# A change to a kernel

A Trainium2 kernel in Tile for eight cores. Each change is traced through the code before it is run; then its result is given, and at the end why.

## The reference

~~~python
import numpy as np
import jax
import jax.numpy as jnp
def _softmax(x, axis=-1):
    return jax.nn.softmax(x, axis=axis)
def _gelu(x):
    return jax.nn.gelu(x, approximate=True)
def _silu(x):
    return jax.nn.silu(x)
def _sigmoid(x):
    return jax.nn.sigmoid(x)
def _layernorm(x, axis=-1, eps=1e-05):
    m = jnp.mean(x, axis=axis, keepdims=True)
    v = jnp.var(x, axis=axis, keepdims=True)
    return (x - m) / jnp.sqrt(v + eps)
def _scatter_add(tgt, idx, src, axis=0):
    return tgt.at[idx].add(src)
def _segment_sum(src, seg, n):
    return jax.ops.segment_sum(src, seg, n)
kernel_name = 'mk_sandwich_d1_jaxref_r8_29403e'
def setup_float32(seed: int=0):
    np.random.seed(seed)
    _w = jnp.asarray
    def _L0_attn_setup():
        import jax, jax.numpy as jnp
        import numpy as np
        import math
        B, L, D, H = (32, 64, 512, 32)
        HD = D // H
        key = jax.random.key(0)
        ks = jax.random.split(key, 9)
        s = 1.0 / math.sqrt(D)
        return {'x': jax.random.normal(ks[0], (B, L, D), jnp.float32), 'Wq': jax.random.normal(ks[1], (D, D), jnp.float32) * s, 'bq': jax.random.normal(ks[2], (D,), jnp.float32) * s, 'Wk': jax.random.normal(ks[3], (D, D), jnp.float32) * s, 'bk': jax.random.normal(ks[4], (D,), jnp.float32) * s, 'Wv': jax.random.normal(ks[5], (D, D), jnp.float32) * s, 'bv': jax.random.normal(ks[6], (D,), jnp.float32) * s, 'Wo': jax.random.normal(ks[7], (D, D), jnp.float32) * s, 'bo': jax.random.normal(ks[8], (D,), jnp.float32) * s}
    _L0_attn_in = _L0_attn_setup()
    def _L0_ffn_setup():
        import jax, jax.numpy as jnp
        import numpy as np
        THRESH_FACTOR = 0.7
        def _bitlinear(x, w, scale):
            w_abs = jnp.abs(w)
            thr = jnp.mean(w_abs) * THRESH_FACTOR
            wq = jnp.sign(w) * (w_abs > thr).astype(w.dtype)
            w_scaled = wq * scale
            return jnp.einsum('bsd,od->bso', x, w_scaled)
        key = jax.random.key(0)
        k1, k2, k3, k4 = jax.random.split(key, 4)
        dim, hidden = (512, 2048)
        x = jax.random.normal(k1, (2, 256, dim), dtype=jnp.float32)
        gate_w = jax.random.normal(k2, (hidden, dim), dtype=jnp.float32) / np.sqrt(dim)
        up_w = jax.random.normal(k3, (hidden, dim), dtype=jnp.float32) / np.sqrt(dim)
        down_w = jax.random.normal(k4, (dim, hidden), dtype=jnp.float32) / np.sqrt(hidden)
        return {'x': x, 'gate_w': gate_w, 'gate_scale': jnp.ones((hidden, 1), jnp.float32), 'up_w': up_w, 'up_scale': jnp.ones((hidden, 1), jnp.float32), 'down_w': down_w, 'down_scale': jnp.ones((dim, 1), jnp.float32)}
    _L0_ffn_in = _L0_ffn_setup()
    _d = {'L0_attn_x': _L0_attn_in['x'], 'L0_attn_Wq': _L0_attn_in['Wq'], 'L0_attn_bq': _L0_attn_in['bq'], 'L0_attn_Wk': _L0_attn_in['Wk'], 'L0_attn_bk': _L0_attn_in['bk'], 'L0_attn_Wv': _L0_attn_in['Wv'], 'L0_attn_bv': _L0_attn_in['bv'], 'L0_attn_Wo': _L0_attn_in['Wo'], 'L0_attn_bo': _L0_attn_in['bo'], 'L0_ffn_gate_w': _L0_ffn_in['gate_w'], 'L0_ffn_gate_scale': _L0_ffn_in['gate_scale'], 'L0_ffn_up_w': _L0_ffn_in['up_w'], 'L0_ffn_up_scale': _L0_ffn_in['up_scale'], 'L0_ffn_down_w': _L0_ffn_in['down_w'], 'L0_ffn_down_scale': _L0_ffn_in['down_scale']}
    _x0 = _d['L0_attn_x']
    _d['L0_attn_x'] = jax.random.normal(jax.random.fold_in(jax.random.key(0), 1), (2, 512, 512), dtype=_x0.dtype)
    del _x0
    return _d
def reference_float32(L0_attn_x, L0_attn_Wq, L0_attn_bq, L0_attn_Wk, L0_attn_bk, L0_attn_Wv, L0_attn_bv, L0_attn_Wo, L0_attn_bo, L0_ffn_gate_w, L0_ffn_gate_scale, L0_ffn_up_w, L0_ffn_up_scale, L0_ffn_down_w, L0_ffn_down_scale):
    def _L0_attn_ref(x, Wq, bq, Wk, bk, Wv, bv, Wo, bo):
        import jax, jax.numpy as jnp
        import numpy as np
        import math
        B, L, D, H = (32, 64, 512, 32)
        HD = D // H
        b, l, d = x.shape
        h, hd = (H, HD)
        q = (x @ Wq.T + bq).reshape(b, l, h, hd).transpose(0, 2, 1, 3)
        k = (x @ Wk.T + bk).reshape(b, l, h, hd).transpose(0, 2, 1, 3)
        v = (x @ Wv.T + bv).reshape(b, l, h, hd).transpose(0, 2, 1, 3)
        scores = jnp.einsum('bhqd,bhkd->bhqk', q, k) / math.sqrt(hd)
        causal = jnp.tril(jnp.ones((l, l), bool))
        scores = jnp.where(causal, scores, -jnp.inf)
        att = jax.nn.softmax(scores, axis=-1)
        out = jnp.einsum('bhqk,bhkd->bhqd', att, v)
        out = out.transpose(0, 2, 1, 3).reshape(b, l, d)
        return out @ Wo.T + bo
    def _L0_ffn_ref(x, gate_w, gate_scale, up_w, up_scale, down_w, down_scale):
        import jax, jax.numpy as jnp
        import numpy as np
        THRESH_FACTOR = 0.7
        def _bitlinear(x, w, scale):
            w_abs = jnp.abs(w)
            thr = jnp.mean(w_abs) * THRESH_FACTOR
            wq = jnp.sign(w) * (w_abs > thr).astype(w.dtype)
            w_scaled = wq * scale
            return jnp.einsum('bsd,od->bso', x, w_scaled)
        gate = _bitlinear(x, gate_w, gate_scale)
        up = _bitlinear(x, up_w, up_scale)
        hidden = jax.nn.silu(gate) * up
        out = _bitlinear(hidden, down_w, down_scale)
        return out
    x = L0_attn_x
    x = x + _layernorm(_L0_attn_ref(_layernorm(x, axis=-1), L0_attn_Wq, L0_attn_bq, L0_attn_Wk, L0_attn_bk, L0_attn_Wv, L0_attn_bv, L0_attn_Wo, L0_attn_bo), axis=-1)
    x = x + _layernorm(_L0_ffn_ref(_layernorm(x, axis=-1), L0_ffn_gate_w, L0_ffn_gate_scale, L0_ffn_up_w, L0_ffn_up_scale, L0_ffn_down_w, L0_ffn_down_scale), axis=-1)
    return x
_drawn_inputs = setup_float32
def setup_float32(seed=0):
    import zlib
    import numpy as np
    out = dict(_drawn_inputs(seed))
    spreads = {'L0_ffn_gate_scale': (1.0, 0.2),
     'L0_ffn_up_scale': (1.0, 0.2),
     'L0_ffn_down_scale': (1.0, 0.2)}
    factors = {}
    for name, (base, spread) in spreads.items():
        noise = np.random.default_rng([zlib.crc32(name.encode()), seed]).standard_normal(out[name].shape)
        drawn = base * np.exp(spread * noise) if base else spread * noise
        out[name] = jnp.asarray(drawn.astype(out[name].dtype))
    for name, factor in factors.items():
        out[name] = (out[name] * factor).astype(out[name].dtype)
    return out
def setup_inputs():
    return {k: jnp.asarray(v).astype(jnp.bfloat16) for k, v in setup_float32(0).items()}
def reference(**inputs):
    out = reference_float32(**{k: v.astype(jnp.float32) for k, v in inputs.items()})
    return jax.tree.map(lambda v: v.astype(jnp.bfloat16), out)
~~~

## The kernel

This version passes the check below. Parts that the changes do not touch are left out, as marked.

~~~python
import concourse.bass as bass
from concourse import mybir
from concourse.replica_groups import CoreAddress, get_dma_mask_from_physical, logical_to_physical_core_id
BF = mybir.dt.bfloat16
F32 = mybir.dt.float32
I32 = mybir.dt.int32
ET = mybir.EngineType
ALU = mybir.AluOpType
ACTF = mybir.ActivationFunctionType
AX = mybir.AxisListType
RG = [list(range(8))]
ALL = ("core_a", "core_b", "hbm")
HG = ("core_b", "hbm")
BIG = -1.0e30
SAFE = 75.0
def input_shard_spec():
    return {
        "L0_attn_x": (None, ALL, None),
        "L0_attn_Wq": (HG, None), "L0_attn_bq": (HG,),
        "L0_attn_Wk": (HG, None), "L0_attn_bk": (HG,),
        "L0_attn_Wv": (HG, None), "L0_attn_bv": (HG,),
        "L0_attn_Wo": (ALL, None),
        "L0_ffn_gate_w": (ALL, None),
        "L0_ffn_up_w": (ALL, None), "L0_ffn_up_scale": (ALL, None),
        "L0_ffn_down_w": (None, ALL),
    }
def kernel(tc, ins, outs):
    nc = tc.nc
    out = outs[0]
    V, A, T, G, S = nc.vector, nc.scalar, nc.tensor, nc.gpsimd, nc.sync
    with (
        tc.sbuf_pool(name="const", bufs=1) as cp,
        tc.sbuf_pool(name="sb", bufs=1) as sb,
        tc.sbuf_pool(name="work", bufs=2) as wk,
        tc.psum_pool(name="ps_s", bufs=2) as ps_s,
        tc.psum_pool(name="ps_o", bufs=1) as ps_o,
        tc.psum_pool(name="ps_m", bufs=2) as ps_m,
    ):
        man = tc.manual_schedule(engines={ET.Pool, ET.SP, ET.PE, ET.Activation, ET.DVE})
        man.__enter__()
        x = sb.tile([128, 512], BF, name="x")
        S.dma_start(out=x[:], in_=ins["L0_attn_x"].rearrange("b t d -> (b t) d"))
        A.preload_act_table_set("natural_log_exp_and_others")
        wqkv = sb.tile([128, 3, 512], BF, name="wqkv")
        for i, n in enumerate(("Wk", "Wq", "Wv")):
            S.dma_start(out=wqkv[:, i, :], in_=ins["L0_attn_" + n][:, :])
        gw = sb.tile([128, 2, 512], BF, name="gw")
        S.dma_start(out=gw[:], in_=ins["L0_ffn_gate_w"].rearrange("(t p) d -> p t d", p=128))
        uw = sb.tile([128, 2, 512], BF, name="uw")
        S.dma_start(out=uw[:], in_=ins["L0_ffn_up_w"].rearrange("(t p) d -> p t d", p=128))
        dw = sb.tile([128, 4, 256], BF, name="dw")
        S.dma_start(out=dw[:], in_=ins["L0_ffn_down_w"].rearrange("(t p) d -> p t d", p=128))
        vecs = cp.tile([128, 1], BF, name="vecs")
        with nc.allow_non_contiguous_dma("small vector"):
            S.dma_start(out=vecs[:, 0:1], in_=ins["L0_attn_bq"].rearrange("(p o) -> p o", o=1))
        bvr = cp.tile([1, 4, 128], BF, name="bvr")
        S.dma_start(out=bvr[:], in_=ins["L0_attn_bv"].rearrange("(o r d) -> o r d", o=1, r=1).broadcast_to([1, 4, 128]))
        wo = sb.tile([64, 512], BF, name="wo")
        S.dma_start(out=wo[:], in_=ins["L0_attn_Wo"][:, :])
        gsr = cp.tile([16, 128], BF, name="gsr")
        S.dma_start(out=gsr[:], in_=ins["L0_ffn_gate_scale"].rearrange("(r p) o -> r (p o)", p=128))
        usb = cp.tile([128, 2], BF, name="usb")
        with nc.allow_non_contiguous_dma("small vector"):
            S.dma_start(out=usb[:], in_=ins["L0_ffn_up_scale"].rearrange("(t p) o -> p (t o)", p=128))
        scd = cp.tile([128, 512], BF, name="scd")
        S.dma_start(out=scd[:], in_=ins["L0_ffn_down_scale"].rearrange("h o -> (o h)").partition_broadcast(128))
        bor = cp.tile([1, 512], BF, name="bor")
        S.dma_start(out=bor[:], in_=ins["L0_attn_bo"].rearrange("(o d) -> o d", o=1))
        xh = []
        for h in range(2):
            t = sb.tile([128, 256], BF, name="xh%d" % h)
# ... lines 72 to 75 left out
        idn = cp.tile([128, 128], BF, name="idn")
# ... lines 77 to 79 left out
        maskq = cp.tile([128, 128], BF, name="maskq")
# ... lines 81 to 83 left out
        maskk = cp.tile([128, 128], BF, name="maskk")
# ... lines 85 to 87 left out
        fold = cp.tile([128, 128], F32, name="fold")
        epst = cp.tile([128, 1], F32, name="epst")
        V.memset(epst[:], 1e-5)
        zero = cp.tile([128, 1], F32, name="zero")
        V.memset(zero[:], 0.0)
        onef = cp.tile([64, 128], F32, name="onef")
        G.memset(onef[:], 1.0)
        nhalf = cp.tile([128, 1], F32, name="nhalf")
        V.memset(nhalf[:], -0.5)
        onesf = cp.tile([128, 128], F32, name="onesf")
        V.memset(onesf[:], 1.0 / (2048 * 512))
        ones = cp.tile([128, 128], BF, name="ones")
        V.memset(ones[:], 1.0)
        sl = sb.tile([128, 2, 2, 256], BF, name="sl")
        V.memset(sl[:], 0.0)
        dpat = cp.tile([128, 2, 32], BF, name="dpat")
        V.memset(dpat[:], 0.0)
        for a in range(2):
            V.memset(dpat[:, a, 16 * a:16 * a + 16], 1.0)
        vz = sb.tile([128, 4, 4, 2, 32], BF, name="vz")
        V.memset(vz[:], 0.0)
        xg = sb.tile([128, 4, 8, 64], BF, name="xg")
        ms_all = sb.tile([128, 8, 3], F32, name="ms_all")
        og = [sb.tile([128, 8, 32], BF, name="og%d" % h) for h in range(2)]
        wgu = [[sb.tile([128, 8, 4, 128], BF, name="wgu%d%d" % (t, g)) for g in range(2)] for t in range(2)]
        wdn = [sb.tile([128, 8, 512], BF, name="wdn%d" % t) for t in range(2)]
        wot = sb.tile([128, 8, 4, 64], BF, name="wot")
        fin = [sb.tile([128, 8, 256], BF, name="fin%d" % h) for h in range(2)]
# ... lines 116 to 120 left out
        def gather(dst, src):
            n = dst
            nd = len(src.shape) - 1
            ax = " ".join("abc"[:nd])
            s = sem.pop()
            if nd > 1:
                dst = dst.rearrange("p r %s -> p r (%s)" % (ax, ax))
                src = src.rearrange("p %s -> p (%s)" % (ax, ax))
            cc.remote_dma_broadcast_einops(dst, src, remote_sem=s, repeat="R p f -> S p R f")
            cc.wait_inc(s, 16, acquire=[n])
        dm = cp.tile([128, 2, 8, 64], BF, name="dm")
# ... lines 132 to 137 left out
        def residual_moments():
            for h in range(2):
                m = sb.tile([128, 1], F32, name="mvx%d" % h)
                for b in range(2):
                    for d in range(2):
                        r = 64 * d + 32 * b
                        G.tensor_copy(out=m[r:r + 32, :], in_=mv1[64 * b + 32 * h:64 * b + 32 * h + 32, 0:1])
                mvx.append(m)
        def residual(h):
            c = sb.tile([128, 256], F32, name="xc%d" % h)
            G.tensor_scalar(out=c[:], in0=xh[h][:], scalar1=mvx[h][:], scalar2=None, op0=ALU.subtract)
            xc.append(c)
        def stats(src, nm):
            st = wk.tile([src.shape[0], 6], F32, name=nm + "st")
            V.bn_stats(out=st[:], in_=src)
            mv = sb.tile([src.shape[0], 2], F32, name=nm + "mv")
            V.bn_aggr(out=mv[:], in_=st[:])
            return mv
        mv = stats(x[:], "l1")
        pm = cp.tile([128, 2], F32, name="pm")
        V.reduce_sum(out=pm[:], in_=idn[:].rearrange("p (j a d) -> p a j d", j=4, a=2), axis=AX.XY)
        pmq = cp.tile([128, 2], F32, name="pmq")
        V.tensor_scalar(out=pmq[:], in0=pm[:], scalar1=0.25, scalar2=None, op0=ALU.mult)
        hself = cp.tile([128, 8], F32, name="hself")
        V.reduce_sum(out=hself[:], in_=idn[:].rearrange("p (h d) -> p h d", h=8), axis=AX.X)
        hsel = cp.tile([128, 8], BF, name="hsel")
        V.tensor_copy(out=hsel[:], in_=hself[:])
        for d in range(2):
            G.tensor_tensor(out=fold[:, 64 * d:64 * d + 64], in0=idn[:, 0:64], in1=idn[:, 64:128], op=ALU.add)
        lnv = wk.tile([128, 1], F32, name="lnv")
        A.activation(out=lnv[:], in_=mv[:, 1:2], func=ACTF.Ln, bias=epst[:])
        rs1 = wk.tile([128, 1], F32, name="rs1")
        A.activation(out=rs1[:], in_=lnv[:], func=ACTF.Exp, scale=-0.5)
        xn = sb.tile([128, 512], BF, name="xn")
        V.tensor_scalar(out=xn[:], in0=x[:], scalar1=mv[:, 0:1], scalar2=rs1[:], op0=ALU.subtract, op1=ALU.mult)
        wT = sb.tile([128, 3, 4, 128], BF, name="wT")
        def w_transpose(i, cpy):
            tq = ps_m.tile([128, 4, 128], BF, name="tq", tag="m")
            for k in range(4):
                T.transpose(tq[:, k, :], wqkv[:, i, 128 * k:128 * k + 128], idn[:])
            cpy(out=wT[:, i, :, :], in_=tq[:])
        def warm(n, w=512):
            wm = ps_m.tile([128, 512], F32, name="wm", tag="m")
            for _ in range(n):
                T.matmul(wm[:, 0:w], lhsT=idn[:], rhs=wT[:, 0].rearrange("p k c -> p (k c)")[:, 0:w],
                         start=True, stop=True)
        w_transpose(0, A.copy)
        xnt = sb.tile([128, 8, 4, 64], BF, name="xnt")
        tps = [ps_s.tile([128, 3 if i == 0 else 1, 128], BF, name="tp%d" % i, tag="s") for i in range(2)]
# ... lines 187 to 197 left out
        msum = sb.tile([128, 3], F32, name="msum")
        for i, w in enumerate((gw, uw)):
            junk = wk.tile([128, 1024], BF, name="junk")
            A.activation(out=junk[:], in_=w[:].rearrange("p a b -> p (a b)"), func=ACTF.Abs,
                         accum_out=msum[:, i:i + 1])
        V.tensor_reduce(out=msum[:, 2:3], in_=dw[:].rearrange("p a b -> p (a b)"), axis=AX.X, op=ALU.add,
                        apply_absolute_value=True)
        gather(ms_all[:], msum[:])
        w_transpose(1, A.copy)
        w_transpose(2, V.tensor_copy)
        raw = [sb.tile([128, 2, 4, 128], BF, name="raw%d" % t) for t in range(3)]
        def raw_gu(t, cpy):
            tr = ps_s.tile([128, 2, 4, 128], BF, name="tr", tag="s")
            for g, w in enumerate((gw, uw)):
                for k in range(4):
                    T.transpose(tr[:, g, k, :], w[:, t, 128 * k:128 * k + 128], idn[:])
            cpy(out=raw[t][:], in_=tr[:])
        raw_gu(0, V.tensor_copy)
        raw_gu(1, V.tensor_copy)
        wot_s = sb.tile([128, 4, 64], BF, name="wot_s")
        tw = ps_m.tile([128, 4, 64], BF, name="tw", tag="m")
        for k in range(4):
            T.transpose(tw[:, k, :], wo[:, 128 * k:128 * k + 128], idn[0:64, 0:64])
        A.copy(out=wot_s[:], in_=tw[:])
        trd = ps_o.tile([128, 2, 4, 128], BF, name="trd", tag="po1")
# ... lines 223 to 225 left out
        A.copy(out=raw[2][:], in_=trd[:])
        gather(wot[:], wot_s[:])
        residual(0)
        bqf = cp.tile([128, 1], F32, name="bqf")
        V.tensor_copy(out=bqf[:], in_=vecs[:])
        bqm = cp.tile([128, 1], F32, name="bqm")
        V.tensor_tensor(out=bqm[:], in0=bqf[:], in1=pmq[:, 1:2], op=ALU.mult)
        usf = cp.tile([128, 2], F32, name="usf")
        V.tensor_copy(out=usf[:], in_=usb[:])
        pms = ps_s.tile([128, 24], F32, name="pms", tag="s")
        T.matmul(pms[:], lhsT=onesf[:], rhs=ms_all[:].rearrange("p r c -> p (r c)"), start=True, stop=True)
        tg = ps_m.tile([128, 16], BF, name="tg", tag="m")
        T.transpose(tg[:], gsr[:], idn[0:16, 0:16])
        gsc = cp.tile([128, 16], F32, name="gsc")
        A.copy(out=gsc[:], in_=tg[:])
        mean = sb.tile([128, 3], F32, name="mean")
        V.reduce_sum(out=mean[:], in_=pms[:].rearrange("p (r c) -> p c r", r=8), axis=AX.X)
        thr = sb.tile([128, 2, 3], F32, name="thr")
# ... lines 244 to 246 left out
        def ternary_ops(t, i):
            dst = sb.tile([128, 512], BF, name="tern%d%d" % (t, i))
            src = (raw[t][:, i] if i < 2 else raw[2][:, t]).rearrange("p k c -> p (k c)")
            gt = sb.tile([128, 512], BF, name="gt%d%d" % (t, i))
            lt = sb.tile([128, 512], BF, name="lt%d%d" % (t, i))
# ... lines 252 to 265 left out
        qz = sb.tile([128, 2, 512], BF, name="qz")
        kT = sb.tile([128, 512], BF, name="kT")
        sq = sb.tile([128, 2, 512], BF, name="sq")
        sk = sb.tile([128, 512], BF, name="sk")
        pk = [ps_o.tile([128, 256], F32, name="pk%d" % i, tag="po%d" % i) for i in range(2)]
        pq = [ps_m.tile([128, 256], F32, name="pq%d" % i, tag="m") for i in range(2)]
        def k_proj(i):
            for k in range(4):
                T.matmul(pk[i][:], lhsT=wT[:, 0, k, :], rhs=xg[:, k, 4 * i:4 * i + 4, :].rearrange("p r t -> p (r t)"),
                         start=(k == 0), stop=(k == 3))
        def q_proj(i):
            for k in range(4):
                T.matmul(pq[i][:], lhsT=wT[:, 1, k, :],
                         rhs=xg[:, k, :, 32 * i:32 * i + 32], start=(k == 0), stop=(k == 3))
        def q_evac(i, a):
            V.tensor_scalar(out=qz[:, a, 256 * i:256 * i + 256], in0=pq[i][:], scalar1=bqf[:],
                            scalar2=pmq[:, a:a + 1], op0=ALU.add, op1=ALU.mult)
# ... lines 283 to 286 left out
        A.copy(out=kT[:, 0:256], in_=pk[0][:])
        A.activation(out=qz[:, 1, 0:256], in_=pq[0][:], func=ACTF.Identity, scale=pmq[:, 1:2], bias=bqm[:])
        ops00[1]()
        ops00[2]()
        gather(wgu[0][0][:].rearrange("p r k c -> p r (k c)"), w_c00[:])
        V.tensor_copy(out=kT[:, 256:512], in_=pk[1][:])
        G.tensor_tensor(out=sk[:], in0=kT[:], in1=kT[:], op=ALU.mult)
        def segs(u):
            if u < 2:
                return [(u, 0, 0), (u, 1, 256)]
            return [(a, kb, 256 * a + 128 * (kb - 2)) for a in range(2) for kb in (2, 3)]
        po = [None, None]
        units = [(h, jp, u) for h in range(2) for jp in range(2) for u in range(3)]
        sps, pts = {}, {}
        def s_unit(i):
            h, jp, u = units[i]
            ps = ps_s.tile([128, 2, 512], F32, name="ps", tag="s")
            for (a, kb, o) in segs(u):
                n = 256 - 64 * kb
                for jj in range(2):
                    g = slice(32 * (2 * jp + jj), 32 * (2 * jp + jj) + 32)
                    T.matmul(ps[:, jj, o:o + n], lhsT=kT[g, 128 * kb:128 * kb + 128],
                             rhs=qz[g, a, 256 * h + 64 * kb:256 * h + 256], start=True, stop=True,
                             tile_position=(g.start, 0))
            sps[i] = ps
        def e_unit(i):
            h, jp, u = units[i]
            ps = sps.pop(i)
            pt = wk.tile([128, 2, 512], BF, name="pt", bufs=8)
            if u < 2:
                A.activation(out=pt[:, :, 0:448], in_=ps[:, :, 0:448], func=ACTF.Exp)
            else:
                A.activation(out=pt[:].rearrange("p j (g c) -> p j g c", c=256)[:, :, :, 0:192],
                             in_=ps[:].rearrange("p j (g c) -> p j g c", c=256)[:, :, :, 0:192], func=ACTF.Exp)
            pts[i] = pt
        def d_unit(i):
            h, jp, u = units[i]
            pt = pts[i]
            if u < 2:
                blk = pt[:].rearrange("p j (g c) -> p (j g) c", c=256)[:, :, 0:64]
            else:
                blk = pt[:].rearrange("p j (g c) -> p (j g) c", c=128)[:, :, 0:64]
            (G if u < 2 else V).tensor_tensor(out=blk, in0=blk, in1=dm[:, h, 0:blk.shape[1], :], op=ALU.mult)
        def pv_unit(i):
            h, jp, u = units[i]
            pt = pts.pop(i)
            if jp == 0 and u == 0:
                po[h] = ps_o.tile([128, 2, 256], F32, name="po%d" % h)
                if h == 1:
                    T.matmul(po[h][:].rearrange("p a q -> p (a q)"), lhsT=idn[:],
                             rhs=sl[:, h].rearrange("p a q -> p (a q)"), start=True, stop=False,
                             skip_group_check=True)
            for (a, kb, o) in segs(u):
                n = 256 - 64 * kb
                for jj in range(2):
                    last = (u == 2 and a == 1 and kb == 3)
                    first = (h == 0 and u == 0 and kb == 0)
                    c0 = 64 * jp + 32 * jj
                    c1 = 64 * (1 - jp) + 32 * jj
                    T.matmul(po[h][c0:c0 + 32, 0, 64 * kb:256], lhsT=vz[:, kb, 2 * jp + jj, a, :],
                             rhs=pt[:, jj, o:o + n], start=first, stop=last, tile_position=(0, c0),
                             skip_group_check=True)
                    T.matmul(po[h][c1:c1 + 32, 1, 64 * kb:256], lhsT=dpat[:, a, :],
                             rhs=pt[:, jj, o:o + n], start=first, stop=last, tile_position=(0, c1),
                             skip_group_check=True)
        recs, ots = [None, None], [None, None]
        def recips(h):
            lnd = wk.tile([128, 256], F32, name="lnd")
            A.activation(out=lnd[:], in_=po[h][:, 1, :], func=ACTF.Ln)
            recs[h] = wk.tile([128, 256], F32, name="rec")
            A.activation(out=recs[h][:], in_=lnd[:], func=ACTF.Exp, scale=-1.0)
            ots[h] = sb.tile([128, 256], BF, name="ot%d" % h)
        def quotients(h, i):
            r0, r1 = 64 * i, 64 * (1 - i)
            V.tensor_tensor(out=ots[h][r0:r0 + 64, :], in0=po[h][r0:r0 + 64, 0, :], in1=recs[h][r1:r1 + 64, :],
                            op=ALU.mult)
        def send(h):
            s = sem.pop()
            cc.remote_dma_broadcast_einops(og[h][:], ots[h][:].rearrange("p (s t) -> p s t", s=8), remote_sem=s,
                                           rearrange="R p S f -> S p R f")
            cc.wait_inc(s, 16, acquire=[og[h][:]])
        def proj_mm(h, ks, pp=None):
            if pp is None:
                pp = ps_o.tile([128, 512], F32, name="pp%d" % h, tag="po%d" % h)
            for k in ks:
                for d in range(2):
                    for b in range(2):
                        r = 64 * d + 32 * b
                        if k < 0:
                            lhsT, rhs = ones[0:1, 0:32], bor[:, 256 * d:256 * d + 256]
                        else:
                            lhsT, rhs = og[h][:, 4 * b + k, :], wot[:, 4 * d:4 * d + 4, k, :]
                        T.matmul(pp[r:r + 32, 0:256], lhsT=lhsT, rhs=rhs, start=(k < 0), stop=(k == 3),
                                 tile_position=(0, r), skip_group_check=True)
            return pp
        def rsqrt(out_, in_, act, scale=1.0):
            if act:
                l = wk.tile([128, 1], F32, name="lnr")
                A.activation(out=l[:], in_=in_, func=ACTF.Ln, bias=epst[:], scale=scale)
                A.activation(out=out_, in_=l[:], func=ACTF.Exp, scale=-0.5)
                return
            v = wk.tile([128, 1], F32, name="veps")
            V.tensor_scalar(out=v[:], in0=in_, scalar1=scale, scalar2=1e-5, op0=ALU.mult, op1=ALU.add)
            G.tensor_tensor(out=out_, in0=v[:], in1=nhalf[:], op=ALU.pow)
        def moments(pp, nm):
            st = sb.tile([128, 2, 6], F32, name=nm + "st")
            V.bn_stats(out=st[:, 0, :], in_=pp[:, 0:256])
            for i in range(2):
                V.tensor_copy(out=st[64 * i:64 * i + 64, 1, :], in_=st[64 - 64 * i:128 - 64 * i, 0, :])
            mm = sb.tile([128, 2], F32, name=nm + "mm")
            V.bn_aggr(out=mm[:], in_=st[:])
            return mm
        class Norm:
            def __init__(self, h, act):
                self.h, self.act = h, act
            def moments(self):
                self.mm = moments(pp[self.h], "l2%d" % self.h)
            def scale2(self):
                self.rs2 = sb.tile([128, 1], F32, name="rs2%d" % self.h)
                rsqrt(self.rs2[:], self.mm[:, 1:2], self.act)
            def centre(self):
                h = self.h
                self.pc = sb.tile([128, 256], F32, name="pc%d" % h)
                V.tensor_scalar(out=self.pc[:], in0=pp[h][:, 0:256], scalar1=self.mm[:, 0:1], scalar2=None,
                                op0=ALU.subtract)
            def x1(self, out_, res):
                V.scalar_tensor_tensor(out=out_, in0=self.pc[:], scalar=self.rs2[:], in1=res, op0=ALU.mult,
                                       op1=ALU.add)
            def raw(self):
                h = self.h
                self.xr = sb.tile([128, 256], BF, name="xr%d" % h)
                self.x1(self.xr[:], xc[h][:])
            def square(self):
                h = self.h
                self.ssq = sb.tile([128, 1], F32, name="ssq%d" % h)
                junk = wk.tile([128, 256], BF, name="sqj")
                A.activation(out=junk[:], in_=self.xr[:], func=ACTF.Square, accum_out=self.ssq[:])
            def scale3(self):
                h = self.h
                sm = pp[h][:, 320:321]
                T.matmul(sm, lhsT=fold[:], rhs=self.ssq[:], start=True, stop=True, skip_group_check=True)
                self.rs3 = sb.tile([128, 1], F32, name="rs3%d" % h)
                rsqrt(self.rs3[:], sm, self.act, 1.0 / 512)
            def transpose(self):
                h = self.h
                self.t2 = ps_m.tile([128, 2, 128], BF, name="t2", tag="m")
                for k in range(2):
                    T.transpose(self.t2[:, k, :], self.xr[:, 128 * k:128 * k + 128], idn[:])
            def spread(self):
                h = self.h
                self.xT = sb.tile([128, 4, 64], BF, name="xT%d" % h)
                V.tensor_copy(out=self.xT[:].rearrange("p (d k) t -> p d k t", d=2),
                              in_=self.t2[:].rearrange("p k (d t) -> p d k t", d=2))
            def diagonal(self):
                h = self.h
                self.dg = sb.tile([64, 64], F32, name="dg%d" % h)
                V.tensor_scalar(out=self.dg[:], in0=idn[0:64, 0:64], scalar1=self.rs3[0:64, :], scalar2=None,
                                op0=ALU.mult)
            def row(self):
                h = self.h
                bc = pp[h][:, 256:320]
                T.matmul(bc, lhsT=onef[:], rhs=self.dg[:], start=True, stop=True, skip_group_check=True)
                self.bcs = sb.tile([128, 64], F32, name="bcs%d" % h)
                V.tensor_copy(out=self.bcs[:], in_=bc)
                self.xTs = sb.tile([128, 4, 64], BF, name="xTs%d" % h)
                V.tensor_tensor(out=self.xTs[:], in0=self.xT[:],
                                in1=self.bcs[:].unsqueeze(1).broadcast_to([128, 4, 64]), op=ALU.mult)
            def wide(self):
                x1w = sb.tile([128, 256], F32, name="x1w%d" % self.h)
                self.x1(x1w[:], xh[self.h][:])
                return x1w
        hid = [sb.tile([128, 16, 64], BF, name="hid%d" % h) for h in range(2)]
        SLOT = ("ssmss", "msmss")
        SUB = ((0, 4), (4, 4), (8, 4), (12, 2), (14, 2))
        def up_mm(h, xT, u, between=lambda: None):
            m0, n = SUB[u]
            tag = SLOT[h][u]
            pg = (ps_m if tag == "m" else ps_s).tile([128, 2, 256], F32, name="pg", tag=tag)
            for g in range(2):
                for i in range(n):
                    t, r = (m0 + i) // 8, (m0 + i) % 8
                    for k in range(4):
                        T.matmul(pg[:, g, 64 * i:64 * i + 64], lhsT=wgu[t][g][:, r, k, :],
                                 rhs=xT[:, k, :], start=(k == 0), stop=(k == 3))
                if g == 0:
                    between()
            return pg
        def up_raw(h, pg, bcs, u=0):
            m0 = SUB[u][0]
            bc = bcs[:].unsqueeze(1).broadcast_to([128, 4, 64])
            gu = [wk.tile([128, 4, 64], F32, name="gu%d" % g) for g in range(2)]
            for g in range(2):
                V.tensor_tensor(out=gu[g][:], in0=pg[:, g, :].rearrange("p (i t) -> p i t", i=4), in1=bc, op=ALU.mult)
            sg = wk.tile([128, 4, 64], F32, name="sgr")
            for i in range(4):
                m = 2 * ((m0 + i) % 8) + (m0 + i) // 8
                A.activation(out=sg[:, i, :], in_=gu[0][:, i, :], func=ACTF.Silu, scale=gsc[:, m:m + 1])
            G.tensor_tensor(out=hid[h][:, m0:m0 + 4, :], in0=gu[1][:], in1=sg[:], op=ALU.mult)
        def up_act(h, pg, u):
            m0, n = SUB[u]
            sg = wk.tile([128, 256], F32, name="sg")
            for i in range(n):
                m = 2 * ((m0 + i) % 8) + (m0 + i) // 8
                A.activation(out=sg[:, 64 * i:64 * i + 64], in_=pg[:, 0, 64 * i:64 * i + 64], func=ACTF.Silu,
                             scale=gsc[:, m:m + 1])
            V.tensor_tensor(out=hid[h][:, m0:m0 + n, :].rearrange("p a b -> p (a b)"),
                            in0=pg[:, 1, 0:64 * n], in1=sg[:, 0:64 * n], op=ALU.mult)
        def down_mm(h):
            pd = ps_m.tile([128, 512], F32, name="pd", tag="m")
            for m in range(16):
                for d in range(2):
                    T.matmul(pd[64 * d:64 * d + 64, 0:256], lhsT=hid[h][:, m, :],
                             rhs=wdn[m // 8][:, m % 8, 256 * d:256 * d + 256],
                             start=(m == 0), stop=(m == 15), tile_position=(0, 64 * d), skip_group_check=True)
            return pd
        def finish(h, pd, x1w, mm, rs):
            y = wk.tile([128, 256], F32, name="y")
            V.tensor_scalar(out=y[:], in0=pd[:, 0:256], scalar1=mm[:, 0:1], scalar2=None, op0=ALU.subtract)
            yo = sb.tile([128, 256], BF, name="yo%d" % h)
            V.scalar_tensor_tensor(out=yo[:], in0=y[:], scalar=rs[:], in1=x1w[:], op0=ALU.mult, op1=ALU.add)
            return yo
        def store(h, eng):
            for d in range(2):
                for b in range(2):
                    eng.dma_start(
                        out=out[b].rearrange("(r h t) (e f) -> e h t r f", h=2, t=32, e=2)[d, h],
                        in_=fin[h][64 * d + 32 * b:64 * d + 32 * b + 32, :, :])
        s_unit(0)
        e_unit(0)
        V.tensor_tensor(out=sq[:, :, 0:256], in0=qz[:, :, 0:256], in1=qz[:, :, 0:256], op=ALU.mult)
# ... lines 517 to 519 left out
        pv = ps_o.tile([128, 4, 128], F32, name="pv", tag="po0")
        T.matmul(pv[:].rearrange("p t c -> p (t c)"), lhsT=ones[0:1, :], rhs=bvr[:].rearrange("p r d -> p (r d)"),
                 start=True, stop=False, skip_group_check=True)
        def v_proj(t):
            for k in range(4):
                T.matmul(pv[:, t, :], lhsT=xg[:, k, 2 * t:2 * t + 2, :].rearrange("p r t -> p (r t)"),
                         rhs=wT[:, 2, k, :], start=False, stop=(k == 3), skip_group_check=True)
        def v_evac(a):
            V.tensor_copy(out=vz[:, :, :, a, 16 * a:16 * a + 16],
                          in_=pv[:].rearrange("p t (j a d) -> p t j a d", j=4, a=2)[:, :, :, a, :])
        pn = ps_o.tile([128, 2, 4, 8], F32, name="pn", tag="po1")
        def q_norms(ts):
            for t in ts:
                for a in range(2):
                    T.matmul(pn[:, 0, t, :], lhsT=sq[:, a, 128 * t:128 * t + 128], rhs=hsel[:], start=(a == 0),
                             stop=(a == 1))
        todo = []
        dst = {}
        for (t, i) in ((0, 1), (1, 0), (1, 1), (0, 2), (1, 2)):
            w, ops = ternary_ops(t, i)
            out_ = (wgu[t][i][:].rearrange("p r k c -> p r (k c)") if i < 2 else wdn[t][:])
            dst[(t, i)] = (out_, w[:])
            todo += ops
        def dve(n):
            for _ in range(min(n, len(todo))):
                todo.pop(0)()
# ... lines 546 to 548 left out
        V.tensor_tensor(out=sq[:, :, 256:512], in0=qz[:, :, 256:512], in1=qz[:, :, 256:512], op=ALU.mult)
        v_proj(0)
        s_unit(2)
        e_unit(2)
        d_unit(1)
        v_proj(1)
        s_unit(3)
        e_unit(3)
        dve(2)
        q_norms((0, 1))
        for t in range(4):
            T.matmul(pn[:, 1, t, :], lhsT=sk[:, 128 * t:128 * t + 128], rhs=hsel[:], start=True, stop=True)
        q_norms((2, 3))
        nmx = sb.tile([128, 2], BF, name="nmx")
        V.tensor_reduce(out=nmx[:], in_=pn[:].rearrange("p i t h -> p i (t h)"), axis=AX.X, op=ALU.max)
        v_proj(2)
        s_unit(4)
        e_unit(4)
        dve(1)
        gather(*dst[(0, 1)])
        d_unit(3)
        pb = ps_m.tile([1, 2, 128], BF, name="pb", tag="m")
        for i in range(2):
            T.transpose(pb[:, i, :], nmx[:, i:i + 1], idn[:])
        v_proj(3)
        bmx = sb.tile([1, 2], F32, name="bmx")
        V.tensor_reduce(out=bmx[:], in_=pb[:], axis=AX.X, op=ALU.max)
        flag = sb.tile([1, 1], I32, name="flag")
        V.tensor_scalar(out=flag[:], in0=bmx[:, 0:1], scalar1=bmx[:, 1:2], scalar2=0.98 * SAFE * SAFE,
                        op0=ALU.mult, op1=ALU.is_gt)
        s_unit(5)
        e_unit(5)
        v_evac(0)
        v_evac(1)
        dve(2)
        s_unit(6)
        ss = sps[6]
        e_unit(6)
        d_unit(4)
        pv_unit(0)
        fv = nc.values_load(flag[0:1, 0:1], engines=[ET.PE, ET.Activation, ET.DVE], min_val=0, max_val=1,
                            skip_runtime_bounds_check_because="flag is 0 or 1 by construction")
        slow_sem = tc.alloc_semaphore("slow")
        with tc.If(fv > 0):
            slow_attention(nc, tc, slow_sem, sb, ps_o, ps_m, po[0], ss, list(pts.values()), idn, qz, kT, vz, dpat, sl,
                           maskq, maskk)
        pp = [None, None]
        d_unit(2)
        s_unit(7)
        e_unit(7)
        pv_unit(1)
        pv_unit(2)
        dve(1)
        gather(*dst[(1, 0)])
        d_unit(5)
        s_unit(8)
# ... lines 605 to 610 left out
        s_unit(9)
        dve(1)
        recips(0)
        e_unit(9)
# ... lines 615 to 620 left out
        s_unit(10)
        e_unit(10)
        dve(2)
        gather(*dst[(1, 1)])
        pv_unit(8)
        warm(1)
        s_unit(11)
        e_unit(11)
        d_unit(9)
        d_unit(10)
        warm(2)
        pp[0] = proj_mm(0, (-1,))
        pv_unit(9)
        residual(1)
        dve(4)
        d_unit(11)
        proj_mm(0, range(4), pp[0])
        pv_unit(10)
        n0, n1 = Norm(0, True), Norm(1, False)
        n0.moments()
        pv_unit(11)
        recips(1)
        n0.scale2()
        n0.centre()
        warm(6)
        quotients(1, 0)
        n0.raw()
        n0.square()
        n0.transpose()
        n0.spread()
        quotients(1, 1)
        send(1)
        dve(1)
        gather(*dst[(0, 2)])
        n0.scale3()
        pp[1] = proj_mm(1, (-1,))
        A.preload_act_table(ACTF.Silu)
        n0.diagonal()
        dve(1)
        pgs = [up_mm(0, n0.xT, 0, n0.row)]
        up_raw(0, pgs[0], n0.bcs)
        proj_mm(1, range(4), pp[1])
        pgs.append(up_mm(0, n0.xTs, 1))
        n1.moments()
        n1.scale2()
        n1.centre()
        dve(2)
        gather(*dst[(1, 2)])
        pgs.append(up_mm(0, n0.xTs, 2))
        up_act(0, pgs[1], 1)
        n1.raw()
        pgs.append(up_mm(0, n0.xTs, 3))
        pgs.append(up_mm(0, n0.xTs, 4))
        n1.transpose()
        n1.spread()
        up_act(0, pgs[2], 2)
        n1.square()
        n1.scale3()
        up_act(0, pgs[3], 3)
        n1.diagonal()
        pgs1 = [up_mm(1, n1.xT, 0)]
        n1.row()
        pgs1.append(up_mm(1, n1.xT, 1))
        up_act(0, pgs[4], 4)
        for u in range(2):
            up_raw(1, pgs1[u], n1.bcs, u)
        for u in range(2, 5):
            pgs1.append(up_mm(1, n1.xTs, u))
            up_act(1, pgs1[u], u)
        A.preload_act_table_set("natural_log_exp_and_others")
        x1w = [n.wide() for n in (n0, n1)]
        def moments4(h, pd):
            mm = moments(pd, "l4%d" % h)
            rs = sb.tile([128, 1], F32, name="rs4%d" % h)
            rsqrt(rs[:], mm[:, 1:2], True)
            return mm, rs
        pd0 = down_mm(0)
        md0 = moments4(0, pd0)
        pd1 = down_mm(1)
        yo = [finish(0, pd0, x1w[0], *md0), finish(1, pd1, x1w[1], *moments4(1, pd1))]
        sems = [sem.pop(), sem.pop()]
        for arm in tc.SwitchCoreId([ET.Pool, ET.SP, ET.Activation], n=256):
            rank = arm.logical % 8
            phys = [logical_to_physical_core_id(arm.logical - rank + r, arm.node_id_4) for r in range(8)]
            masks = [get_dma_mask_from_physical(p, phys[0]) for p in phys]
            dst = CoreAddress.from_physical(phys[0])
            for h in range(2):
                cc.remote_dma(fin[h][:, rank, :], yo[h][:], remote_sem=sems[h], pid=dst.pnc, routing_id=dst.rid,
                              dma_engine_mask=masks[rank])
                if rank == 0:
                    cc.wait_inc(sems[h], sum(m.bit_count() for m in masks), acquire=[fin[h][:]])
            if rank == 0:
                store(0, A)
# ... lines 714 to 716 left out
def slow_attention(nc, tc, sem, sb, ps_o, ps_m, po0, ss, pts, idn, qz, kT, vz, dpat, sl, maskq, maskk):
    V, A, T = nc.vector, nc.scalar, nc.tensor
    qn = sb.tile([128, 2, 512], BF, name="qn")
    kn = sb.tile([128, 2, 512], BF, name="kn")
    vd = sb.tile([128, 4, 4, 2, 64], BF, name="vd")
    e = sb.tile([128, 2], F32, name="e")
    ne = sb.tile([128, 2], F32, name="ne")
    mpad = sb.tile([128, 128], BF, name="mpad")
    spt = sb.tile([128, 2, 2, 512], BF, name="spt")
    rec = sb.tile([128, 512], F32, name="srec")
    tm = ps_m.tile([128, 128], BF, name="tm", tag="m")
    pb = [ps_o.tile([128, 512], F32, name="pslow", tag="po1")] * 2
    count = [0]
    def step(eng, *fs):
        if count[0]:
            eng.wait_ge(sem, count[0])
        for f in fs:
            last = f()
        last.then_inc(sem, 1)
        count[0] += 1
    done = {}
    with tc.tile_critical(name="slow", done=done):
# ... lines 739 to 746 left out
        for a in range(2):
            step(V, lambda: V.tensor_scalar(out=kn[:, a, :], in0=kT[:], scalar1=ne[:, a:a + 1], scalar2=e[:, a:a + 1],
                                            op0=ALU.mult, op1=ALU.add))
            step(V, lambda: V.tensor_copy(out=vd[:, :, :, a, 0:32], in_=vz[:, :, :, a, :]))
            for kb in range(4):
                step(V, lambda: V.tensor_copy(out=vd[:, kb, :, a, 32:64],
                                              in_=dpat[:, a:a + 1, :].broadcast_to([128, 4, 32])))
        step(V, lambda: V.memset(mpad[:], 0.0))
        for qt in range(4):
            w = 128 * (qt + 1)
            for jp in range(2):
                for jj in range(2):
                    step(T, *[lambda a=a: T.matmul(
                        ss[:, a, 0:w], lhsT=qn[64 * jp + 32 * jj:64 * jp + 32 * jj + 32, a, 128 * qt:128 * qt + 128],
                        rhs=kT[64 * jp + 32 * jj:64 * jp + 32 * jj + 32, 0:w], start=True, stop=True,
                        tile_position=(64 * jp + 32 * jj, 0)) for a in range(2)])
                    for a in range(2):
                        step(V, lambda: V.tensor_tensor(out=ss[:, a, w - 128:w], in0=ss[:, a, w - 128:w],
                                                        in1=maskq[:], op=ALU.add))
                        c = 32 * (2 * jp + jj) + 16 * (1 - a)
                        step(V, lambda: V.tensor_reduce(out=mpad[:, c:c + 1], in_=ss[:, a, 0:w], axis=AX.X,
                                                        op=ALU.max, negate=True))
            step(T, lambda: T.transpose(tm[:], mpad[:], idn[:]))
            for a in range(2):
# ... lines 771 to 773 left out
        for jp in range(2):
            for kb in range(4):
                n = 512 - 128 * kb
                q = slice(128 * kb, 512)
                for a in range(2):
                    step(T, *[lambda jj=jj: T.matmul(
                        ss[:, jj, 0:n], lhsT=kn[64 * jp + 32 * jj:64 * jp + 32 * jj + 32, a, 128 * kb:128 * kb + 128],
                        rhs=qn[64 * jp + 32 * jj:64 * jp + 32 * jj + 32, a, q], start=True, stop=True,
                        tile_position=(64 * jp + 32 * jj, 0)) for jj in range(2)])
                    for jj in range(2):
                        step(V, lambda: V.tensor_tensor(out=ss[:, jj, 0:128], in0=ss[:, jj, 0:128],
                                                        in1=maskk[:], op=ALU.add))
                    step(A, lambda: A.activation(out=spt[:, a, :, 0:n], in_=ss[:, :, 0:n], func=ACTF.Exp))
                step(T, *[lambda a=a, jj=jj: T.matmul(
                    pb[jp][64 * jj:64 * jj + 64, q], lhsT=vd[:, kb, 2 * jp + jj, a, :], rhs=spt[:, a, jj, 0:n],
                    start=(kb == 0 and a == 0), stop=(kb == 3 and a == 1), tile_position=(0, 64 * jj),
                    skip_group_check=True) for a in range(2) for jj in range(2)])
            for jj in range(2):
                step(V, lambda: V.reciprocal(out=rec[64 * jj + 32:64 * jj + 64, :],
                                             in_=pb[jp][64 * jj + 32:64 * jj + 64, :]))
                for h in range(2):
                    step(V, lambda: V.tensor_tensor(
                        out=sl[64 * jp + 32 * jj:64 * jp + 32 * jj + 32, h, 0, :].rearrange("p (r t) -> p r t", r=8),
                        in0=pb[jp][64 * jj:64 * jj + 32, :].rearrange("p (r h t) -> p r h t", r=8, h=2)[:, :, h, :],
                        in1=rec[64 * jj + 32:64 * jj + 64, :].rearrange("p (r h t) -> p r h t", r=8, h=2)[:, :, h, :],
                        op=ALU.mult))
        for t in (ss, *pts):
            step(V, lambda: V.memset(t[:], 0.0))
        step(V, lambda: V.memset(sl[:, :, 1, :], 1.0))
        step(T, lambda: T.matmul(po0[:].rearrange("p a q -> p (a q)"), lhsT=idn[:],
                                 rhs=sl[:, 0].rearrange("p a q -> p (a q)"), start=True, stop=False,
                                 skip_group_check=True))
        step(V, lambda: V.memset(qz[:], 0.0))
        step(V, lambda: V.memset(vz[:], 0.0))
        step(V, lambda: V.memset(dpat[:], 0.0))
        done[(sem, count[0])] = [t[:] for t in [qn, kn, vd, e, ne, mpad, spt, rec, tm, qz, vz, dpat, sl, kT, idn,
                                                maskq, maskk, po0, ss, *pts, pb[0]]]
~~~

## The check

Each version is built for the chip and then run in the instruction-level simulator with its race detector on. The run must end, and the outputs must be finite and agree with the reference within bounds. A version can fail by a data race, a semaphore race, a deadlock, NaN or inf, wrong values, a read of memory that it has not written, or a refusal by the build. The simulator fills memory that was never written with NaN and refuses most reads of bytes that still belong to an earlier tile. Tile gives a tile its slot at its first write; tiles of one tag take their slots in the order in which the code first writes them, while other ready work may be reordered; a deadlock over slots is found when the kernel is built.

## Change 1, to the kernel above

~~~diff
--- before.py
+++ after.py
@@ -574,7 +574,7 @@
         bmx = sb.tile([1, 2], F32, name="bmx")
         V.tensor_reduce(out=bmx[:], in_=pb[:], axis=AX.X, op=ALU.max)
         flag = sb.tile([1, 1], I32, name="flag")
-        V.tensor_scalar(out=flag[:], in0=bmx[:, 0:1], scalar1=bmx[:, 1:2], scalar2=0.98 * SAFE * SAFE,
+        V.tensor_scalar(out=flag[:], in0=bmx[:, 0:1], scalar1=bmx[:, 1:2], scalar2=0.0,
                         op0=ALU.mult, op1=ALU.is_gt)
         s_unit(5)
         e_unit(5)
~~~

### Trace

1. The diff has one hunk. `scalar2=0.98 * SAFE * SAFE` in the op that writes `flag` (SBUF, [1,1] I32) becomes `scalar2=0.0`. The inputs `bmx[:, 0:1]` and `bmx[:, 1:2]` keep their shapes. No semaphore, tag or slot changes. `flag` feeds `nc.values_load` and `tc.If(fv > 0)`.

2. Operand legality: the old immediate was 0.98*75*75 = 5512.5 and the new one is 0.0. Both are fp32 immediates, the op is still mult then is_gt, and the result is still 0 or 1, inside `min_val=0, max_val=1`. The build sees the same instructions.

3. What is the flag now? `sq` and `sk` are squares of q and k, summed per head through `hsel`, and `bmx` holds their maxima. Each maximum over 512 tokens and 8 heads of random projections is positive. Their product exceeds 0.0, so flag = 1 and all cores enter `slow_attention`. With 5512.5 the branch depended on the data; now it is always taken.

4. Who holds what on entry? `pv_unit(0)` has popped pts[0]; `pts` still holds units 1 to 6, and `ss` is unit 6's score tile, already read by `e_unit(6)`. `pslow` takes tag po1, whose previous user `pn` was reduced into `nmx` earlier. Tag "pt" has 8 buffers, so units 1 to 6 can all be live.

5. Does the step chain order the engines? The first step has count 0 and no wait; the next waits for 1, and so on. Each step waits for all earlier steps, and a multi-matmul step increments on its last matmul, which the Trainium skill (TensorE: Matmul & The Clock Gate) says finishes last. Lines 739 to 746 and 771 to 773 are left out, so qn, e and ne are not judged. For jp=0 and jp=1 the same `pslow` is used, but the reads of jp=0 are earlier steps than the start matmul of jp=1.

6. What does the slow arm leave? `sl[:, h, 0, :]` holds finished quotients and `sl[:, :, 1, :]` holds 1.0. `po0` receives idn times `sl[:, 0]` with `start=True`: columns 0:256 are quotients and columns 256:512 are ones. Then `qz`, `vz`, `dpat`, `ss` and the six pt tiles become 0. Later pv units are meant to add zero.

7. Do they only add? `first = (h == 0 and u == 0 and kb == 0)` does not mention jp. The units list gives 0=(0,0,0), 1=(0,0,1), 2=(0,0,2), 3=(0,1,0), 6=(1,0,0). Units 1 and 2 have u = 1 and 2, so start is False and they add 0. Unit 3 has h=0 and u=0, and `segs(0)` begins with (0,0,0), so kb=0 and `first` is True.

8. Unit 3 by numbers: jp=1, so c0 = 64, 96 and c1 = 0, 32. The numerator matmul writes `po[0][64:128, 0, 0:256]` with start=True, with lhsT `vz` = 0 and rhs `pts[3]` = 0. The other writes `po[0][0:64, 1, 0:256]` with start=True and lhsT `dpat` = 0. The PSUM page of the Trainium skill states that a first_mm matmul overwrites its outputs. So the quotients on partitions 64:128 and the ones on partitions 0:64 become 0. In the fast branch this start is harmless, since those halves receive jp=1 sums there for the first time.

9. Could unit 3 run before the branch? Its call is on an unprinted line, but `po[0]` exists only after `pv_unit(0)`, and the branch block follows directly, so unit 3 comes after the slow arm. Its kb=1 segment and units 4 and 5 add zero products only, so nothing restores the ones.

10. Then `recips(0)` computes Ln of `po[0][:, 1, :]` with no bias. On partitions 0:64 the input is 0, giving -inf in `lnd`, and Exp with scale -1 gives +inf in `recs[0]`. `quotients(0, 1)` would multiply `po[0][64:128, 0]` = 0 by `recs[0][0:64]` = inf, which is NaN. The value goes through `send(0)` into projection and output.

11. Half h=1: `first` is False throughout, and its idn matmul starts the bank from `sl[:, 1]`. Later units use qz = 0, giving exp(0) = 1 times vz = 0, so that half keeps its ones and stays finite.

12. Weighing: the branch is certain, and the zeroed denominator follows from printed lines on every schedule. A race in the omitted slow-arm lines is only possible. The forecast is inf, then NaN, arising at `recips(0)`.

Verdict before the run: it produces NaN or inf (chance of passing: 5 in 100).

### Result

The version produced NaN or inf.

~~~text
concourse.bass_interp.WorkerFailure: Worker process crashed during simulation: 1 (exit code 1), 2 (exit code 1), 3 (exit code 1), 4 (exit code 1), 5 (exit code 1), 6 (exit code 1), 7 (exit code 1), 8 (exit code 1)
Worker 1 raised bass_rust.NonfiniteError: dt.float32@po0_500_set+256:[[512, 128], [1, 256]]_acted has 16384 nonfinite elements, 50%
(The other workers' errors are in this exception's `raised`, and on stderr.)
~~~

## Trying a fix

Step 8 found it: `first` lacks jp, so unit 3 overwrites the slow arm's ones. The message's `po0` view at +256 is `po[h][:, 1, :]`; its 16384 nonfinite elements, 50%, are step 10's partitions 0:64 times 256. Only unit 0 may start the bank.

~~~diff
--- before.py
+++ after.py
@@ -341,5 +341,5 @@
                 for jj in range(2):
                     last = (u == 2 and a == 1 and kb == 3)
-                    first = (h == 0 and u == 0 and kb == 0)
+                    first = (h == 0 and jp == 0 and u == 0 and kb == 0)
                     c0 = 64 * jp + 32 * jj
                     c1 = 64 * (1 - jp) + 32 * jj
~~~

Unit 3 now adds zeros to the quotients and ones. In the untaken fast case, unit 0's starts touch all four quadrants of this one-bank tile, so the bits of unit 3's columns are clear and its first write still overwrites. No count, slot or space changes. The remaining risk is a wrong value or a race in the slow arm that the infinity hid, since some of its lines are left out; the printed lines look consistent. Chance of passing: 86 in 100.

The patched version passed the check.

The pass confirms that the restart was the fault and that, with the slow arm always taken, values agree; the patched version was not run on a chip. The patch cures the fault and gives up nothing. "Only unit 0 may start the bank" is too narrow: the slow arm's identity matmul into `po0` also has `start=True`, rightly. The forecast's fast case was not run, since the flag stays 1; the printed starts support it.

## Why change 1 failed

The rule is the PSUM page's of the Trainium skill: `first_mm` overwrites whatever its output held, while a matmul without it adds where the bit is set and overwrites where it is clear. After the slow arm's identity matmul all bits of the bank are set, so an unstarted later unit adds zero.

In the original the 5512.5 threshold likely kept the branch untaken, where unit 3's start is the first jp=1 write.

On a chip the failing version is harmed too: the overwrite destroys denominators and the jp=1 numerators, whatever Ln gives for 0.

The trace in hindsight. The forecast was right. Steps 7 and 8 decided it. Step 6 has one slip in order: the code clears `ss` and the `pt` tiles before the matmul into `po0`, and only `qz`, `vz` and `dpat` after it. The forecast does not depend on it. The message confirms step 10's first link; the run stopped there, so its later inf and NaN are not run. All eight workers failing fits step 3's claim that every core enters the branch. Step 5 set aside the left-out lines of `slow_attention`; step 9 placed the unprinted `pv_unit(3)` after the branch from printed lines, but its place before `recips(0)` is not printed, and step 4 rested on the unprinted `e_unit(1)`. Step 11 names only `vz` = 0, which protects the numerators; the ones of h=1 are kept because `dpat` is 0 as well, and its conclusion stands.

To carry over. When a change makes a rare branch certain, follow every accumulator that the branch rewrites and look for a later matmul whose start flag is still true, by evaluating the flag for each unit after the join.
